# A change to a kernel

A Trainium2 kernel in raw Bass. Each change is traced through the code before it is run; then its result is given, and at the end why.

## The kernel

This version passes the check below. Parts that the changes do not touch are left out, as marked.

~~~python
from contextlib import ExitStack
from math import prod
import concourse.bass as bass
from concourse import mybir
F32 = mybir.dt.float32
F32R = mybir.dt.float32r
I32 = mybir.dt.int32
ALU = mybir.AluOpType
ACT = mybir.ActivationFunctionType
AX_X = mybir.AxisListType.X
P = 128
BANK = 512
NEG_INF = -1e30
XQ = {1: 0, 2: 1, 7: 2, 6: 3, 4: 4, 5: 5, 3: 6}
WQ = {1: 0, 2: 1, 3: 2, 5: 3, 7: 4, 6: 5, 4: 6}
NP = 7
def cond_resid_kernel(nc, x, fside, shared_gate, prompt_type, Wg, Wu, Wd, Sg, Su, Sd, W1, b1, v, out):
    B, S, D = x.shape
    E, _, F = Wg.shape
    A = W1.shape[1]
    KD = D // P
    NT = S // BANK
    NJ = S // P
    NEXP = E + 1
    FT = F // P
    CHUNK = 4
    PAIR = 2
    LAG = 2
    HB = LAG + 1
    RING = 6
    RAWS = 2
    JB = BANK // D
    NB = NJ // JB
    PIECE = 2
    XA = D + 1
    uses, groups = [], []
    for e in range(E):
        for c in range(FT // CHUNK):
            n0 = len(uses)
            for f in range(CHUNK):
                uses.append((e, c * CHUNK + f))
# ... lines 42 to 55 stand in the diff
    x_dram = x.rearrange("b (h j p) d -> b h p j d", p=P, j=PIECE)
    out_dram = out.rearrange("b (h j p) d -> b h p j d", p=P, j=PIECE)
    with ExitStack() as ctx:
        base = (nc.sbuf_base + 511) // 512 * 512
        cursor = [base]
        def place(name, shape, dt, offset):
            return nc.alloc_sbuf_tensor_at(name, shape, dt, offset=offset)
        def sb(name, shape, dt=F32):
            offset = cursor[0]
            cursor[0] += (prod(shape[1:]) * 4 + 31) // 32 * 32
            return place(name, shape, dt, offset)
        def bank(name):
            return ctx.enter_context(nc.psum_tensor(name, [P, BANK], F32))
        def sem(name):
            return ctx.enter_context(nc.semaphore(name))
        xT = sb("xT", [P, B, KD, S])
        l1_at = []
        xs_hi, xs_lo = [], []
        for b in range(B):
            l1_at.append(cursor[0])
            xs_hi.append(sb(f"xs_hi{b}", [P, NP, BANK], F32R))
            xs_lo.append(sb(f"xs_lo{b}", [P, NP, BANK], F32R))
            cursor[0] = l1_at[b] + 5 * S * 4 + (NJ * XA * 4 + 511) // 512 * 512 + S * 4
        s_tmp = [place(f"s_tmp{n}", [P, BANK], F32, l1_at[n // 2] + (2 * NP + n % 2) * BANK * 4) for n in range(4)]
        raw = sb("raw", [P, RAWS, 8, PAIR * P])
        raw_d = sb("raw_d", [P, RAWS, PAIR, D])
        wd_hi = sb("wd_hi", [P, RING, D], F32R)
        wd_lo = sb("wd_lo", [P, RING, D], F32R)
        wq_hi = sb("wq_hi", [P, RING // 2, NP, P], F32R)
        wq_lo = sb("wq_lo", [P, RING // 2, NP, P], F32R)
        x_at = cursor[0]
        wq_hi2 = sb("wq_hi2", [P, RING // 2, NP, P], F32R)
        wq_lo2 = sb("wq_lo2", [P, RING // 2, NP, P], F32R)
        x_nat = place("x_nat", [P, B, NJ, D], F32, x_at)
        silu0 = sb("silu0", [P, 2, BANK])
        silu1 = sb("silu1", [P, BANK])
        p7_sb = sb("p7_sb", [P, BANK])
        v_part = sb("v_part", [P, BANK])
# ... lines 94 to 100 stand in the diff
        sg = sb("sg", [P, B])
        sg_rest = sb("sg_rest", [P, B])
        gates = sb("gates", [P, B, NEXP])
        ptype_i = sb("ptype_i", [P, B], I32)
        ptype = sb("ptype", [P, B])
        is_pre = sb("is_pre", [P, B])
        is_post = sb("is_post", [P, B])
        w_before = sb("w_before", [P, B])
        w_after = sb("w_after", [P, B])
# ... lines 110 to 113 left out
        W1_sb = sb("W1_sb", [P, KD, A])
# ... lines 115 to 121 left out
        before = sb("before", [P, P])
        after = sb("after", [P, P])
# ... lines 124 to 144 left out
        assert cursor[0] <= nc.sbuf_usable_end
        score, score_self, max_before, qmax, attnT, carry, x1, probT = [], [], [], [], [], [], [], []
        for b in range(B):
            at = l1_at[b]
            for name, where in (("score", score), ("score_self", score_self), ("max_before", max_before),
                                ("qmax", qmax)):
                where.append(place(f"{name}{b}", [P, S], F32, at))
                at += S * 4
            attnT.append(place(f"attnT{b}", [A, S], F32, at))
            at += S * 4
            carry.append(place(f"carry{b}", [NJ, S], F32, at))
            at += S * 4
            x1.append(place(f"x1_{b}", [P, NJ, XA], F32, at))
            probT.append(score_self[b][:].rearrange("p (j q) -> p j q", q=P))
        acc = [[bank(f"acc{d}{t}") for t in range(NT)] for d in range(KD)]
        g_ps = bank("g_ps")
        e_ps = bank("e_ps")
        v_ps = [bank(f"v_ps{i}") for i in range(2)]
        x_loaded = [[sem(f"x_loaded{b}{i}") for i in range(NJ // PIECE)] for b in range(B)]
        gates_loaded = sem("gates_loaded")
        l1_loaded = sem("l1_loaded")
        ones_ready = sem("ones_ready")
        blank_ready = sem("blank_ready")
        warm_done = sem("warm_done")
        ident_ready = sem("ident_ready")
        const_step = sem("const_step")
        gate_step = sem("gate_step")
        xT_done = sem("xT_done")
        xT_copied = sem("xT_copied")
        s_done = [sem(f"s_done{b}") for b in range(B)]
        xs_own = sem("xs_own")
        xs_hi_done = [sem(f"xs_hi_done{b}") for b in range(B)]
        xs_split = [sem(f"xs_split{b}") for b in range(B)]
        staged = [sem(f"staged{s}") for s in range(RAWS)]
        t_step = sem("t_step")
        gu0_hi_done = sem("gu0_hi_done")
        gu0_split = sem("gu0_split")
        gu_hi_done = sem("gu_hi_done")
        gu_split = sem("gu_split")
        d_hi_done = sem("d_hi_done")
        d_split = sem("d_split")
        p_done = {q: sem(f"p{q}_done") for q in range(1, NP + 1)}
# ... lines 187 to 193 left out
        h_done = [sem(f"h_done{t}") for t in range(NT)]
        h_hi_done = [sem(f"h_hi_done{t}") for t in range(NT)]
        h_split = [sem(f"h_split{t}") for t in range(NT)]
        down_done = [sem(f"down_done{t}") for t in range(NT)]
        acc_read = [sem(f"acc_read{t}") for t in range(NT)]
# ... lines 199 to 231 left out
        ATTN = [e_ps, g_ps]
        X1 = [[e_ps, g_ps], [g_ps, e_ps]]
        SCORE = [[e_ps, g_ps], [acc[d][NT - 1] for d in range(KD)]]
        COL = e_ps[:, 0:NJ]
        SUM = [ps[0:NJ, 0:D + 1] for ps in (v_ps[0], acc[0][NT - 1])]
        POOLED = [v_ps[1], v_ps[0], *(acc[d][0] for d in range(KD))]
        def weights(n):
            hi, lo = (wq_hi, wq_lo) if n % RING < RING // 2 else (wq_hi2, wq_lo2)
# ... lines 240 to 271 stand in the diff
            sp.dma_start(W1_sb[:], W1.rearrange("(k p) a -> p k a", p=P)).then_inc(l1_loaded, 16)
            sp.dma_start(b1_sb[:], b1.unsqueeze(1)).then_inc(l1_loaded, 16)
# ... lines 274 to 280 stand in the diff
                    sp.dma_start(out_dram[b, i], x_nat[:, b, i * PIECE:(i + 1) * PIECE, :]).then_inc(stored, 16)
            sp.wait_ge(stored, 16 * B * NJ // PIECE)
        @block.gpsimd
        def _(pool):
            steps = [0]
            t_steps = [0]
            def const(ins):
                steps[0] += 1
                ins.then_inc(const_step, 1)
                pool.wait_ge(const_step, steps[0])
            def t_made(ins):
                t_steps[0] += 1
                ins.then_inc(t_step, 1)
                pool.wait_ge(t_step, t_steps[0])
# ... lines 295 to 299 left out
            def split(src, hi, lo, n, hi_done, hi_count, lo_done):
                nc.gpsimd.tensor_tensor(hi, src, zero[:, 0:1].unsqueeze(2).broadcast_to([P, n, P]),
                                        ALU.add).then_inc(hi_done, 1)
                pool.wait_ge(hi_done, hi_count)
                nc.gpsimd.tensor_tensor(lo, src, hi.bitcast(F32), ALU.subtract).then_inc(lo_done, 1)
            def combine(s, cols):
                w = raw[:, s, :, cols]
                n = cols.stop - cols.start
                t_made(nc.gpsimd.tensor_tensor(w[:, 4:6, :], w[:, 1:4:2, :],
                                               w[:, 0:1, :].broadcast_to([P, 2, n]), ALU.subtract))
                t_made(nc.gpsimd.tensor_tensor(w[:, 6, :], w[:, 3, :], w[:, 4, :], ALU.add))
                t_made(nc.gpsimd.tensor_tensor(w[:, 7, :], w[:, 2, :], w[:, 6, :], ALU.subtract))
            def split_d(n):
                s, j = n // PAIR % RAWS, n % PAIR
                if n >= RING:
                    pool.wait_ge(down_done[1], final_group[n - RING] + 1)
                nc.gpsimd.tensor_tensor(wd_hi[:, n % RING, :], raw_d[:, s, j, :], zero[:, 0:1].broadcast_to([P, D]),
                                        ALU.add).then_inc(d_hi_done, 1)
                pool.wait_ge(d_hi_done, n + 1)
                nc.gpsimd.tensor_tensor(wd_lo[:, n % RING, :], raw_d[:, s, j, :], wd_hi[:, n % RING, :].bitcast(F32),
                                        ALU.subtract).then_inc(d_split, 1)
            def split_tile(n):
                s, j = n // PAIR % RAWS, n % PAIR
                cols = slice(j * P, (j + 1) * P)
                hi, lo = weights(n)
                w = raw[:, s, :, cols]
                if j == 0:
                    pool.wait_ge(staged[s], (n // PAIR // RAWS + 1) * 3 * 16)
                if n == 0:
                    split(w[:, 1:3, :], hi[:, 0:2, :], lo[:, 0:2, :], 2, gu0_hi_done, 1, gu0_split)
                    combine(s, cols)
                    split(w[:, 3:8, :], hi[:, 2:NP, :], lo[:, 2:NP, :], NP - 2, gu_hi_done, 1, gu_split)
                else:
                    if n == 1:
# ... lines 334 to 344 stand in the diff
                    const(nc.gpsimd.affine_select(out=m[:], in_=ones[:], compare_op=ALU.is_gt, fill=0.0, base=0,
                                                  pattern=[[sign, P]], channel_multiplier=-sign))
                for m, sign in ((blk_before, 1), (blk_after, -1)):
                    const(nc.gpsimd.affine_select(out=m[:], in_=ones[0:NJ, 0:NJ], compare_op=ALU.is_gt, fill=0.0,
                                                  base=0, pattern=[[sign, NJ]], channel_multiplier=-sign))
                const(nc.gpsimd.affine_select(out=eye[:], in_=ones[:, 0:NJ * NJ].rearrange("p (i j) -> p i j", j=NJ),
                                              compare_op=ALU.is_equal, fill=0.0, base=0,
                                              pattern=[[1, NJ], [-1, NJ]], channel_multiplier=0))
                const(nc.gpsimd.iota(pos_i[:], pattern=[[P, NJ]], base=0, channel_multiplier=1))
                const(nc.gpsimd.tensor_copy(pos[:], pos_i[:]))
            def flags():
                pool.wait_ge(l1_loaded, 4 * 16)
                const(nc.gpsimd.tensor_scalar(v_rep[:], ones[0:A, :], v_sb[:, 0:1], None, ALU.mult))
# ... lines 358 to 360 left out
                const(nc.gpsimd.tensor_scalar(w_before[:], is_post[:], -1.0, 1.0, ALU.mult, ALU.add))
                const(nc.gpsimd.tensor_scalar(w_after[:], is_pre[:], -1.0, 1.0, ALU.mult, ALU.add))
                const(nc.gpsimd.tensor_tensor(w_self[:], is_pre[:], is_post[:], ALU.add))
                for flag, w in ((f_before, w_before), (f_after, w_after), (f_self, w_self)):
                    const(nc.gpsimd.tensor_scalar(flag[:], w[:], 1.0, -NEG_INF, ALU.subtract, ALU.mult))
                const(nc.gpsimd.tensor_tensor(cnt_slope[:], w_before[:], w_after[:], ALU.subtract))
                const(nc.gpsimd.tensor_scalar(cnt_rest[:], w_after[:], float(S - 1), None, ALU.mult))
                const(nc.gpsimd.tensor_tensor(cnt_rest[:], cnt_rest[:], w_self[:], ALU.add))
            def masks(b):
                one = slice(b, b + 1)
                const(nc.gpsimd.tensor_scalar(cnt[:, b, :], pos[:], cnt_slope[:, one], cnt_rest[:, one],
                                              ALU.mult, ALU.add))
                const(nc.gpsimd.tensor_scalar(mask[:, b, :], ident[:], w_self[:, one], None, ALU.mult))
                for m, w in ((before, w_before), (after, w_after)):
                    const(nc.gpsimd.tensor_scalar(mask_part[:], m[:], w[:, one], None, ALU.mult))
                    const(nc.gpsimd.tensor_tensor(mask[:, b, :], mask[:, b, :], mask_part[:], ALU.add))
                const(nc.gpsimd.tensor_scalar(blk_mask[:, b, :], blk_before[:], w_before[0:NJ, one], None, ALU.mult))
                const(nc.gpsimd.tensor_scalar(blk_part[:], blk_after[:], w_after[0:NJ, one], None, ALU.mult))
                const(nc.gpsimd.tensor_tensor(blk_mask[:, b, :], blk_mask[:, b, :], blk_part[:], ALU.add))
                for m in (mask[:, b, :], blk_mask[:, b, :]):
                    const(nc.gpsimd.tensor_scalar(m, m, 1.0, -NEG_INF, ALU.subtract, ALU.mult))
            EXTRA = {12: constants, 16: flags, 20: lambda: masks(0), 24: lambda: masks(1)}
            for n in range(NU):
# ... lines 384 to 386 left out
            assert steps[0] == CONST_STEPS
            for b in range(B):
                pool.wait_ge(p_done[3], end_of_b[b] + 1)
                nc.gpsimd.memset(x1[b][:, :, D:XA], 1.0).then_inc(x1_ones, 1)
                pool.wait_ge(dve_l1, DVE_L1["qmax", b])
                nc.gpsimd.tensor_tensor(carry[b][:].rearrange("i (j p) -> i j p", p=P),
                                        blk_mask[:, b, :].unsqueeze(2).broadcast_to([NJ, NJ, P]),
                                        qmax[b][0:NJ, :].rearrange("i (j p) -> i j p", p=P),
# ... lines 395 to 419 stand in the diff
                if i >= 2:
                    act.wait_ge(h_done[0], i - 1)
                nc.scalar.activation(silu0[:, i % 2, :], g_ps[:], ACT.Silu).then_inc(silu0_done, 1)
            def keep_p7(i):
                act.wait_ge(p_done[7], i + 1)
                if i:
                    act.wait_ge(up1_done, i)
                nc.scalar.activation(p7_sb[:], e_ps[:], ACT.Copy).then_inc(p7_copied, 1)
            def keep_v(i):
                act.wait_ge(p_done[6], i + 1)
                if i:
                    act.wait_ge(gate1_done, i)
                nc.scalar.activation(v_part[:], v_ps[i % 2][:], ACT.Copy).then_inc(v_copied, 1)
            def gate_second(i):
                act.wait_ge(gate1_done, i + 1)
                if i:
                    act.wait_ge(h_done[1], i)
                nc.scalar.activation(silu1[:], gate1[:], ACT.Silu).then_inc(silu1_done, 1)
            def round_h(t, i):
# ... lines 439 to 445 stand in the diff
                                     bias=b1_sb[:, 0:1]).then_inc(tanh_done, 1)
            def copy_score(b, t):
                act.wait_ge(score_done, b * NT + t + 1)
                nc.scalar.activation(score[b][:, t * BANK:(t + 1) * BANK], SCORE[b][t][:],
                                     ACT.Copy).then_inc(score_copied, 1)
            def copy_self(b, t):
                nc.scalar.activation(score_self[b][:, t * BANK:(t + 1) * BANK], SCORE[b][t][:], ACT.Identity,
                                     bias=f_self[:, b:b + 1]).then_inc(self_copied, 1)
            def copy_col(b):
                act.wait_ge(col_done, 1)
                nc.scalar.activation(score_col[:, b, :], COL, ACT.Copy).then_inc(col_ready, 1)
            def copy_x1(b, *banks):
                for n in banks:
                    act.wait_ge(x1_done, b * NB + n + 1)
                    nc.scalar.activation(x1[b][:, n * JB:(n + 1) * JB, 0:D],
                                         X1[b][n % 2][:].rearrange("p (j d) -> p j d", d=D),
                                         ACT.Copy).then_inc(x1_copied, 1)
# ... lines 463 to 465 left out
            def copy_sum(b):
                act.wait_ge(sum_done, b + 1)
                nc.scalar.activation(blk_sum[:, b, :], SUM[b], ACT.Copy).then_inc(sum_copied, 1)
# ... lines 469 to 473 left out
            def exp_probs(b, blocks):
                act.wait_ge(dve_l1, DVE_L1["parg", b])
                act.wait_ge(col_ready, b + 1)
                for j in blocks:
                    nc.scalar.activation(probT[b][:, j, :], probT[b][:, j, :], ACT.Exp,
                                         bias=score_col[:, b, j:j + 1]).then_inc(prob_done, 1)
            def first_bank(k):
                if k == 0:
                    tanh(0, 0)
                elif k == 1:
                    copy_score(0, 0)
                    copy_self(0, 0)
                elif k in (2, 3):
                    copy_x1(0, 2 * (k - 2))
            def second_bank(k):
                if k == 0:
                    tanh(0, 1)
                elif k == 1:
                    copy_score(0, 1)
# ... lines 493 to 523 stand in the diff
            exp_probs(0, range(NJ))
            copy_sum(0)
            for t in range(NT):
                tanh(1, t)
            for t in range(NT):
                copy_score(1, t)
            for t in range(NT):
                copy_self(1, t)
            copy_x1(1, 0)
            copy_col(1)
            copy_x1(1, 1, 2, 3)
            exp_blocks(1)
            copy_sum(1)
            exp_probs(1, range(HEAD))
            exp_carry(1)
            exp_probs(1, range(HEAD, NJ))
# ... lines 540 to 556 stand in the diff
                    dve.wait_ge(xs_split[0], NP)
                if q == 7:
                    ins = nc.vector.tensor_tensor(dst, a11, a21, ALU.subtract)
                elif q == 5:
                    ins = nc.vector.scalar_tensor_tensor(out=dst, in0=a21, scalar=-1.0, in1=a22,
# ... lines 562 to 592 stand in the diff
                return gates[:, b, e:e + 1]
            def second_gate(i):
                dve.wait_ge(p_done[4], i + 1)
                dve.wait_ge(v_copied, i + 1)
                if i:
                    dve.wait_ge(silu1_done, i)
                nc.vector.tensor_tensor(gate1[:], e_ps[:], v_part[:], ALU.add).then_inc(gate1_done, 1)
            def second_up(i):
                dve.wait_ge(p_done[5], i + 1)
                dve.wait_ge(p7_copied, i + 1)
                nc.vector.tensor_tensor(up1[:], v_ps[i % 2][:], p7_sb[:], ALU.add).then_inc(up1_done, 1)
            def hidden_second(i):
# ... lines 605 to 623 stand in the diff
                half = slice(t * BANK, (t + 1) * BANK)
                dve.wait_ge(down_done[t], i + 1)
                for d in range(KD):
                    nc.vector.tensor_tensor(xT[:, b, d, half], acc[d][t][:], xT[:, b, d, half],
                                            ALU.add).then_inc(acc_read[t], 1)
            counted = [0]
            def step_done(name, b, ins):
                counted[0] += 1
                assert DVE_L1[name, b] == counted[0], (name, b)
                ins.then_inc(dve_l1, 1)
# ... lines 634 to 640 left out
            def max_scan_before(b):
                sc = score[b]
                dve.wait_ge(score_copied, NT * (b + 1))
                if b == 0:
                    dve.wait_ge(col_ready, 1)
                step_done("before", b, nc.vector.tensor_tensor_scan(
                    max_before[b][:, 1:S], sc[:, 0:S - 1], sc[:, 0:S - 1], NEG_INF, ALU.max, ALU.max))
            def max_scan_after(b):
                sc = score[b]
                step_done("after", b, nc.vector.tensor_tensor_scan(
                    qmax[b][:, S - 2::-1], sc[:, S - 1:0:-1], sc[:, S - 1:0:-1], NEG_INF, ALU.max, ALU.max))
            def max_join_before(b):
                after_step("before", b)
                dve.wait_ge(self_copied, NT * (b + 1))
                step_done("max1", b, nc.vector.scalar_tensor_tensor(
                    out=score_self[b][:], in0=max_before[b][:], scalar=f_before[:, b:b + 1],
                    in1=score_self[b][:], op0=ALU.add, op1=ALU.max))
            def max_join_after(b):
                after_step("max1", b)
                step_done("qmax", b, nc.vector.scalar_tensor_tensor(
                    out=qmax[b][:], in0=qmax[b][:], scalar=f_after[:, b:b + 1],
                    in1=score_self[b][:], op0=ALU.add, op1=ALU.max))
            def prob_args(b):
                after_step("qmax", b)
                step_done("parg", b, nc.vector.tensor_tensor(
                    probT[b], mask[:, b, :].unsqueeze(1).broadcast_to([P, NJ, P]),
                    qmax[b][:].rearrange("p (j q) -> p j q", q=P), ALU.subtract))
            def block_maxima(b):
                dve.wait_ge(score_copied, NT * (b + 1))
# ... lines 670 to 672 left out
                step_done("diag", b, nc.vector.tensor_tensor(
                    blk_max_diag[:, b, :], blk_max[0:NJ, b, :], ident[0:NJ, 0:NJ], ALU.mult))
                after_step("diag", b)
                step_done("blkcol", b, nc.vector.tensor_reduce(
                    blk_max_col[:, b:b + 1], blk_max_diag[:, b, :], AX_X, ALU.add))
                dve.wait_ge(col_ready, b + 1)
                step_done("earg", b, nc.vector.tensor_tensor(
                    e_blk[:, b, :], score_col[:, b, :], blk_max[:, b, :], ALU.subtract))
            def score_columns(b):
                products = max_before[b][:].rearrange("p (j l) -> p j l", l=P)
                dve.wait_ge(score_copied, NT * (b + 1))
                step_done("colprod", b, nc.vector.tensor_tensor(
                    products, score[b][:].rearrange("p (j l) -> p j l", l=P),
                    ident[:].unsqueeze(1).broadcast_to([P, NJ, P]), ALU.mult))
                after_step("colprod", b)
                nc.vector.tensor_reduce(score_col[:, b, :], products, AX_X, ALU.add).then_inc(col_ready, 1)
            def block_weights(b):
                dve.wait_ge(e_done, b + 1)
                step_done("ediag", b, nc.vector.tensor_tensor(
                    e_diag[:, b], e_blk[:, b, :].unsqueeze(2).broadcast_to([P, NJ, NJ]), eye[:], ALU.mult))
            def finish(b, blocks):
                for j in blocks:
                    ps = POOLED[j % len(POOLED)]
                    dve.wait_ge(pool_done, b * NJ + j + 1)
                    step_done(f"den{j}", b, nc.vector.tensor_tensor(den[:, b, j:j + 1], ps[:, D:D + 1],
                                                                    cnt[:, b, j:j + 1], ALU.mult))
# ... lines 699 to 701 left out
                    nc.vector.scalar_tensor_tensor(out=x_nat[:, b, j, :], in0=ps[:, 0:D],
                                                   scalar=rden[:, b, j:j + 1], in1=x1[b][:, j, 0:D],
                                                   op0=ALU.mult, op1=ALU.add).then_inc(out_done, 1)
            def second_layer(k):
# ... lines 706 to 709 left out
                elif k == 3:
                    max_scan_before(0)
                elif k == 4:
                    max_scan_after(0)
                elif k == 5:
                    max_join_before(0)
                    max_join_after(0)
                    prob_args(0)
                    block_maxima(0)
            for i in range(NG):
# ... lines 720 to 743 stand in the diff
            finish(0, range(HEAD))
            block_maxima(1)
            max_ends(1)
            max_scan_before(1)
            max_scan_after(1)
            block_weights(1)
            max_join_before(1)
            max_join_after(1)
            prob_args(1)
            finish(0, range(HEAD, NJ))
            finish(1, range(NJ))
        @block.tensor
        def _(pe):
            def transpose_x(b, *halves):
# ... lines 758 to 765 stand in the diff
                            mm = nc.tensor.transpose(acc[k][t][:, j * P:(j + 1) * P],
                                                     x_nat[:, b, t * n + j, k * P:(k + 1) * P], ident[:])
                        mm.then_inc(xT_done, 1)
            def keep_busy(n):
                for k in range(n):
                    nc.tensor.matmul(v_ps[k % 2][:], blank[:, 0:P], blank[:], start=True, stop=True)
            def three_pass(ps, w_hi, w_lo, a_hi, a_lo, start, stop):
                nc.tensor.matmul(ps, w_hi, a_hi, start=start, stop=False, skip_group_check=True)
                nc.tensor.matmul(ps, w_lo, a_hi, start=False, stop=False, skip_group_check=True)
                return nc.tensor.matmul(ps, w_hi, a_lo, start=False, stop=stop, skip_group_check=True)
            def product(q, i, ps, start):
                b, n = groups[i][:2]
                if i == first_of_b[b]:
                    pe.wait_ge(xs_split[b], XQ[q] + 1)
                hi, lo = weights(n)
                three_pass(ps[:], hi[:, WQ[q], :], lo[:, WQ[q], :], xs_hi[b][:, XQ[q], :], xs_lo[b][:, XQ[q], :],
                           start, True).then_inc(p_done[q], 1)
            def gate_start(i):
                n = groups[i][1]
                if n == 0 and i == 0:
                    pe.wait_ge(gu0_split, 1)
                elif i == first_group[n]:
                    pe.wait_ge(gu_split, n + 1)
# ... lines 789 to 796 left out
            def p7(i):
                if i == 0:
                    pe.wait_ge(gu_split, 1)
# ... lines 800 to 804 left out
            def p6(i):
                product(6, i, v_ps[i % 2], False)
# ... lines 807 to 809 left out
            def p5(i):
                pe.wait_ge(v_copied, i + 1)
                product(5, i, v_ps[i % 2], False)
            def p3(i):
                pe.wait_ge(up1_done, i + 1)
                product(3, i, v_ps[i % 2], False)
            def down(t, i):
                b, n, first, end = groups[i]
                if i == first_group[n]:
                    pe.wait_ge(d_split, n + 1)
                if first and acc_before[i]:
                    pe.wait_ge(acc_read[t], KD * acc_before[i])
                elif first:
                    pe.wait_ge(xT_copied, B * KD * NT)
                pe.wait_ge(h_split[t], i + 1)
                for d in range(KD):
                    cols = slice(d * P, (d + 1) * P)
                    mm = three_pass(acc[d][t][:], wd_hi[:, n % RING, cols], wd_lo[:, n % RING, cols],
                                    h_hi[t][:, i % HB, :], h_lo[t][:, i % HB, :], first, end)
                mm.then_inc(down_done[t], 1)
            def attn(b, t):
                pe.wait_ge(acc_read[t], KD * acc_of_b[b])
                for k in range(KD):
                    mm = nc.tensor.matmul(ATTN[t][0:A, :], W1_sb[:, k, :],
                                          xT[:, b, k, t * BANK:(t + 1) * BANK], start=k == 0, stop=k == KD - 1)
                mm.then_inc(attn_done, 1)
            def score_row(b, t):
                pe.wait_ge(tanh_done, b * NT + t + 1)
                nc.tensor.matmul(SCORE[b][t][:], v_rep[:], attnT[b][:, t * BANK:(t + 1) * BANK],
# ... lines 839 to 844 left out
            def transpose_x1(b, *banks):
                for n in banks:
                    if n >= 2:
                        pe.wait_ge(x1_copied, b * NB + n - 1)
                    for j in range(JB):
                        for k in range(KD):
                            tok = (n * JB + j) * P
                            mm = nc.tensor.transpose(X1[b][n % 2][:, j * D + k * P:j * D + (k + 1) * P],
                                                     xT[:, b, k, tok:tok + P], ident[:])
# ... lines 854 to 862 left out
            def pooled(b, blocks):
                for j in blocks:
# ... lines 865 to 872 left out
                for j in blocks:
# ... lines 874 to 879 left out
            def first_bank(k):
# ... lines 881 to 884 left out
                elif k == 1:
                    score_row(0, 0)
                elif k in (2, 3):
                    transpose_x1(0, 2 * (k - 2))
            def second_bank(k):
                if k in range(4):
                    pe.wait_ge(silu0_done, L1_AT + k + 2)
                if k == 0:
                    attn(0, 1)
                elif k == 1:
                    score_row(0, 1)
# ... lines 896 to 917 stand in the diff
                if i + 1 < NG:
                    gate_end(i + 1)
                p3(i)
                if i + 1 < NG:
                    p7(i + 1)
                    p6(i + 1)
                if i >= LAG:
                    down(1, i - LAG)
                second_bank(i - L1_AT)
            for t in range(NT):
                down(t, NG - LAG)
            block_sums(0)
            for t in range(NT):
                down(t, NG - 1)
            pe.wait_ge(sum_copied, 1)
            pe.wait_ge(h_done[0], NG)
            pooled(0, range(HEAD))
            for t in range(NT):
                attn(1, t)
            pooled(0, range(HEAD, HEAD + 1))
            for t in range(NT):
# ... lines 939 to 945 left out
            pe.wait_ge(self_copied, B * NT)
# ... lines 947 to 952 left out
def kernel(**inputs):
# ... lines 954 to 958 left out
    for name in _INS:
        a = np.ascontiguousarray(inputs[name])
        arrays[f"in_{name}"] = a
        args.append(nc.dram_tensor(f"in_{name}", a.shape, mybir.dt.from_np(a.dtype), kind="ExternalInput").ap())
    args.append(nc.dram_tensor("out_x", inputs["x"].shape, F32, kind="ExternalOutput").ap())
    cond_resid_kernel(nc, *args)
    return run_bass_kernel_spmd(nc, [arrays], core_ids=[0]).results[0]["out_x"]
~~~

## The check

Each version is built for the chip and then run in the instruction-level simulator with its race detector on. The run must end, and the outputs must be finite and agree with the reference within bounds. A version can fail by a data race, a semaphore race, a deadlock, NaN or inf, wrong values, a read of memory that it has not written, or a refusal by the build. The simulator fills memory that was never written with NaN and refuses most reads of bytes that still belong to an earlier tile.

## Change 1, to the kernel above

~~~diff
--- before.py
+++ after.py
@@ -42,14 +42,25 @@
             for b in range(B):
                 for f in range(CHUNK):
                     groups.append((b, n0 + f, f == 0, f == CHUNK - 1))
+    n0 = len(uses)
+    for f in (*range(FT), *range(FT - RING)):
+        uses.append((E, f))
     for b in range(B):
         for f in range(FT):
-            uses.append((E, f))
-            groups.append((b, len(uses) - 1, f == 0, f == FT - 1))
+            groups.append((b, n0 + f + b * (FT - RING), f == 0, f == FT - 1))
     NU, NG = len(uses), len(groups)
     final_group = [max(i for i, g in enumerate(groups) if g[1] == n) for n in range(NU)]
     first_group = [min(i for i, g in enumerate(groups) if g[1] == n) for n in range(NU)]
     first_of_b = [min(i for i, g in enumerate(groups) if g[0] == b) for b in range(B)]
+    round_at = {}
+    for n in range(2, NU):
+        at = n - 2
+        if n >= CHUNK:
+            at = max(first_group[n] - 7 + n % CHUNK, max(round_at) + 1)
+        if n >= RING:
+            at = max(at, final_group[n - RING])
+        assert at <= first_group[n] - 2 and at not in round_at
+        round_at[at] = n
     end_of_b = [max(i for i, g in enumerate(groups) if g[0] == b) for b in range(B)]
     acc_before = [sum(g[3] for g in groups[:i]) for i in range(NG)]
     acc_of_b = [acc_before[end_of_b[b]] + 1 for b in range(B)]
@@ -94,7 +105,7 @@
         gate1 = sb("gate1", [P, BANK])
         up1 = sb("up1", [P, BANK])
         blank = place("blank", [P, BANK], F32R, cursor[0])
-        h = [sb(f"h{t}", [P, BANK]) for t in range(NT)]
+        h1 = sb("h1", [P, BANK])
         h_hi = [sb(f"h_hi{t}", [P, HB, BANK], F32R) for t in range(NT)]
         h_lo = [sb(f"h_lo{t}", [P, HB, BANK], F32R) for t in range(NT)]
         probs = sb("probs", [P, B, E])
@@ -240,32 +251,34 @@
             return hi[:, n % RING % (RING // 2)], lo[:, n % RING % (RING // 2)]
         CONST_STEPS = 2 + 2 + 1 + 1 + 1 + 7 + 3 + 3 + B * (2 + 4 + 3 + 2)
         SQ = {7: 0, 5: 1, 6: 2, 3: 3}
+        BLOCK = {1: (0, 0), 2: (0, 1), 4: (1, 1)}
         def x_source(b, q):
             if q in SQ:
                 return s_tmp[SQ[q]][:]
-            t, k = {1: (0, 0), 2: (0, 1), 4: (1, 1)}[q]
-            return xT[:, b, k, t * BANK:(t + 1) * BANK]
+            t, k = BLOCK[q]
+            return xT[:, b, k, t * BANK:(t + 1) * BANK] if b else acc[k][t][:]
+        def h_of(t, i):
+            return h1[:] if t else v_ps[i % 2][:]
         block = ctx.enter_context(nc.Block())
+        def load_pair(queue, m):
+            e, f = uses[m * PAIR]
+            g, u, d = (Wg[e], Wu[e], Wd[e]) if e < E else (Sg, Su, Sd)
+            s, cols = m % RAWS, slice(f * P, (f + PAIR) * P)
+            queue.dma_start(raw[:, s, 1:3, :],
+                            g[:, cols].rearrange("(k p) f -> p k f", p=P)).then_inc(staged[s], 16)
+            queue.dma_start(raw[:, s, 0:4:3, :],
+                            u[:, cols].rearrange("(k p) f -> p k f", p=P)).then_inc(staged[s], 16)
+            queue.dma_start(raw_d[:, s, :, :],
+                            d[cols, :].rearrange("(j p) d -> p j d", p=P)).then_inc(staged[s], 16)
         @block.sync
         def _(sp):
             def load_x(b, t):
                 n = NJ // PIECE // NT
                 for i in range(t * n, (t + 1) * n):
                     sp.dma_start(x_nat[:, b, i * PIECE:(i + 1) * PIECE, :], x_dram[b, i]).then_inc(x_loaded[b][i], 16)
-            def load_pair(m):
-                e, f = uses[m * PAIR]
-                g, u, d = (Wg[e], Wu[e], Wd[e]) if e < E else (Sg, Su, Sd)
-                s, cols = m % RAWS, slice(f * P, (f + PAIR) * P)
-                sp.dma_start(raw[:, s, 1:3, :],
-                             g[:, cols].rearrange("(k p) f -> p k f", p=P)).then_inc(staged[s], 16)
-                sp.dma_start(raw[:, s, 0:4:3, :],
-                             u[:, cols].rearrange("(k p) f -> p k f", p=P)).then_inc(staged[s], 16)
-                sp.dma_start(raw_d[:, s, :, :],
-                             d[cols, :].rearrange("(j p) d -> p j d", p=P)).then_inc(staged[s], 16)
-            load_x(0, 0)
-            load_pair(0)
-            load_x(0, 1)
-            load_pair(1)
+            for t in range(NT):
+                load_x(0, t)
+            load_pair(sp, 1)
             for t in range(NT):
                 load_x(1, t)
             sp.dma_start(ptype_i[:], prompt_type.unsqueeze(0).broadcast_to([P, B])).then_inc(l1_loaded, 16)
@@ -274,7 +287,7 @@
             sp.dma_start(v_sb[:], v.unsqueeze(1)).then_inc(l1_loaded, 16)
             for m in range(RAWS, NU // PAIR):
                 sp.wait_ge(d_split, (m - RAWS + 1) * PAIR)
-                load_pair(m)
+                load_pair(sp, m)
             for b in range(B):
                 for i in range(NJ // PIECE):
                     sp.wait_ge(out_done, b * NJ + (i + 1) * PIECE)
@@ -334,11 +347,8 @@
                         combine(s, cols)
                     elif j == 0:
                         combine(s, slice(0, PAIR * P))
-                    if n >= RING:
-                        pool.wait_ge(p_done[3], final_group[n - RING] + 1)
-                    elif n >= RING // 2:
-                        pool.wait_ge(xT_done, B * KD * NT)
-                    split(w[:, 1:8, :], hi, lo, NP, gu_hi_done, n + 1, gu_split)
+                    pool.wait_ge(gu_hi_done, n + 1)
+                    nc.gpsimd.tensor_tensor(lo, w[:, 1:8, :], hi.bitcast(F32), ALU.subtract).then_inc(gu_split, 1)
                 split_d(n)
             def constants():
                 for m, sign in ((before, 1), (after, -1)):
@@ -395,25 +405,34 @@
                                         ALU.subtract).then_inc(carry_arg, 1)
         @block.scalar
         def _(act):
+            load_pair(act, 0)
             act.dma_start(probs[:], fside.unsqueeze(0).broadcast_to([P, B, E])).then_inc(gates_loaded, 16)
             act.dma_start(sg[:], shared_gate.unsqueeze(0).broadcast_to([P, B])).then_inc(gates_loaded, 16)
             act.wait_ge(ones_ready, 2)
             nc.scalar.activation(warm[:], zero[:], ACT.Silu).then_inc(warm_done, 1)
-            def copy_xT(b):
-                for t in range(NT):
-                    for k in range(KD):
-                        act.wait_ge(xT_done, (b * NT + t) * KD + k + 1)
-                        nc.scalar.activation(xT[:, b, k, t * BANK:(t + 1) * BANK], acc[k][t][:],
-                                             ACT.Copy).then_inc(xT_copied, 1)
+            def copy_xT(b, *blocks):
+                for t, k in blocks:
+                    act.wait_ge(xT_done, (b * NT + t) * KD + k + 1)
+                    nc.scalar.activation(xT[:, b, k, t * BANK:(t + 1) * BANK], acc[k][t][:],
+                                         ACT.Copy).then_inc(xT_copied, 1)
             def round_x(b, q):
-                src = x_source(b, q)
                 if q in SQ:
                     act.wait_ge(s_done[b], SQ[q] + 1)
-                nc.scalar.activation(xs_hi[b][:, XQ[q], :], src, ACT.Copy).then_inc(xs_hi_done[b], 1)
+                elif b == 0:
+                    act.wait_ge(xT_done, BLOCK[q][0] * KD + BLOCK[q][1] + 1)
+                nc.scalar.activation(xs_hi[b][:, XQ[q], :], x_source(b, q), ACT.Copy).then_inc(xs_hi_done[b], 1)
+            def round_w(n):
+                act.wait_ge(t_step, 3 * (n // PAIR + 2 if n >= PAIR else n + 1))
+                if n >= RING:
+                    act.wait_ge(p_done[3], final_group[n - RING] + 1)
+                elif n >= RING // 2:
+                    act.wait_ge(xT_done, B * KD * NT)
+                s, j = n // PAIR % RAWS, n % PAIR
+                nc.scalar.activation(weights(n)[0], raw[:, s, 1:8, j * P:(j + 1) * P], ACT.Copy).then_inc(gu_hi_done, 1)
             def seed(i):
                 act.wait_ge(p_done[1], i + 1)
                 if i >= 2:
-                    act.wait_ge(h_done[0], i - 1)
+                    act.wait_ge(h_split[0], i - 1)
                 nc.scalar.activation(v_ps[i % 2][:], g_ps[:], ACT.Copy).then_inc(seeded, 1)
             def gate_first(i):
                 act.wait_ge(p_done[2], i + 1)
@@ -439,7 +458,7 @@
                 act.wait_ge(h_done[t], i + 1)
                 if i >= HB:
                     act.wait_ge(down_done[t], i - HB + 1)
-                nc.scalar.activation(h_hi[t][:, i % HB, :], h[t][:], ACT.Copy).then_inc(h_hi_done[t], 1)
+                nc.scalar.activation(h_hi[t][:, i % HB, :], h_of(t, i), ACT.Copy).then_inc(h_hi_done[t], 1)
             def tanh(b, t):
                 act.wait_ge(attn_done, b * NT + t + 1)
                 nc.scalar.activation(attnT[b][:, t * BANK:(t + 1) * BANK], ATTN[t][0:A, :], ACT.Tanh,
@@ -493,31 +512,40 @@
                     copy_self(0, 1)
                 elif k in (2, 3):
                     copy_x1(0, 2 * (k - 2) + 1)
-            copy_xT(0)
-            for q in (7, 6, 4, 5, 3):
-                round_x(0, q)
+            round_x(0, 1)
+            copy_xT(0, (0, 0))
+            round_x(0, 2)
+            copy_xT(0, (1, 1))
+            round_x(0, 7)
             seed(0)
+            round_x(0, 6)
+            round_x(0, 4)
+            round_x(0, 5)
+            round_x(0, 3)
             gate_first(0)
-            copy_xT(1)
+            copy_xT(0, (0, 1), (1, 0))
             keep_p7(0)
             keep_v(0)
+            round_w(1)
+            copy_xT(1, (0, 0), (0, 1), (1, 0), (1, 1))
+            ROUND_X1 = {1: (1, 2, 7), 2: (6, 4, 5), 3: (3,)}
             for i in range(NG):
+                if i + 1 < NG:
+                    seed(i + 1)
                 gate_second(i)
                 if i + 1 < NG:
-                    seed(i + 1)
+                    gate_first(i + 1)
                 round_h(1, i)
                 first_bank(i - L1_AT)
                 if i + 1 < NG:
-                    gate_first(i + 1)
                     keep_p7(i + 1)
+                round_h(0, i)
+                if i + 1 < NG:
                     keep_v(i + 1)
-                if i == 1:
-                    for q in (1, 2, 7):
-                        round_x(1, q)
-                elif i == 2:
-                    for q in (6, 4, 5, 3):
-                        round_x(1, q)
-                round_h(0, i)
+                if i in round_at:
+                    round_w(round_at[i])
+                for q in ROUND_X1.get(i, ()):
+                    round_x(1, q)
                 second_bank(i - L1_AT)
             exp_blocks(0)
             exp_carry(0)
@@ -540,17 +568,12 @@
         @block.vector
         def _(dve):
             nc.vector.memset(blank[:].bitcast(F32), 0.0).then_inc(blank_ready, 1)
-            dve.wait_ge(gates_loaded, 2 * 16)
-            nc.vector.tensor_scalar(sg_rest[:], sg[:], -1.0, 1.0, ALU.mult, ALU.add).then_inc(gate_step, 1)
-            dve.wait_ge(gate_step, 1)
-            for b in range(B):
-                nc.vector.tensor_scalar(gates[:, b, 0:E], probs[:, b, :], sg_rest[:, b:b + 1], None,
-                                        ALU.mult).then_inc(gate_step, 1)
-                nc.vector.tensor_copy(gates[:, b, E:NEXP], sg[:, b:b + 1]).then_inc(gate_step, 1)
             def half_of(b, t, k):
                 return xT[:, b, k, t * BANK:(t + 1) * BANK]
             def combine_x(b, q):
                 a11, a12, a21, a22 = (half_of(b, t, k) for t in range(NT) for k in range(KD))
+                if b == 0:
+                    a12, a21 = acc[1][0][:], acc[0][1][:]
                 s1n, s2 = s_tmp[SQ[5]][:], s_tmp[SQ[6]][:]
                 dst = s_tmp[SQ[q]][:]
                 if b:
@@ -562,31 +585,39 @@
                                                          op0=ALU.mult, op1=ALU.subtract)
                 elif q == 6:
                     dve.wait_ge(s_done[b], SQ[5] + 1)
-                    ins = nc.vector.scalar_tensor_tensor(out=dst, in0=s1n, scalar=-1.0, in1=a11,
+                    ins = nc.vector.scalar_tensor_tensor(out=dst, in0=s1n, scalar=-1.0,
+                                                         in1=acc[0][0][:] if b == 0 else a11,
                                                          op0=ALU.mult, op1=ALU.subtract)
                 else:
                     dve.wait_ge(s_done[b], SQ[6] + 1)
                     ins = nc.vector.tensor_tensor(dst, a12, s2, ALU.subtract)
                 ins.then_inc(s_done[b], 1)
-            def round_first(q):
-                nc.vector.tensor_copy(xs_hi[0][:, XQ[q], :], x_source(0, q)).then_inc(xs_own, 1)
-            def rest_x(b, q, hi_ready):
-                dve.wait_ge(*hi_ready)
+            def rest_x(b, q):
+                dve.wait_ge(xs_hi_done[b], XQ[q] + 1)
                 nc.vector.tensor_tensor(xs_lo[b][:, XQ[q], :], x_source(b, q),
                                         xs_hi[b][:, XQ[q], :].bitcast(F32), ALU.subtract).then_inc(xs_split[b], 1)
-            for n, q in enumerate((1, 2)):
-                dve.wait_ge(xT_copied, n + 1)
-                round_first(q)
-                rest_x(0, q, (xs_own, n + 1))
-            dve.wait_ge(xT_copied, KD * NT)
+            rest_x(0, 1)
+            rest_x(0, 2)
+            dve.wait_ge(xT_done, KD + 1)
+            dve.wait_ge(xT_copied, 1)
             combine_x(0, 7)
+            dve.wait_ge(xT_copied, 2)
             combine_x(0, 5)
-            rest_x(0, 7, (xs_hi_done[0], 1))
             combine_x(0, 6)
+            rest_x(0, 7)
             combine_x(0, 3)
-            for n, q in enumerate((6, 4, 5, 3)):
-                rest_x(0, q, (xs_hi_done[0], n + 2))
+            for q in (6, 4, 5, 3):
+                rest_x(0, q)
+            dve.wait_ge(gates_loaded, 2 * 16)
+            nc.vector.tensor_scalar(sg_rest[:], sg[:], -1.0, 1.0, ALU.mult, ALU.add).then_inc(gate_step, 1)
+            dve.wait_ge(gate_step, 1)
+            for b in range(B):
+                nc.vector.tensor_scalar(gates[:, b, 0:E], probs[:, b, :], sg_rest[:, b:b + 1], None,
+                                        ALU.mult).then_inc(gate_step, 1)
+                nc.vector.tensor_copy(gates[:, b, E:NEXP], sg[:, b:b + 1]).then_inc(gate_step, 1)
             dve.wait_ge(gate_step, 1 + 2 * B)
+            COMBINE_X1 = {0: (7, 5), 1: (6, 3)}
+            REST_X1 = {1: (1, 2, 7), 2: (6, 4, 5), 3: (3,)}
             def gate_of(i):
                 b, n = groups[i][:2]
                 e = uses[n][0]
@@ -605,19 +636,17 @@
                 dve.wait_ge(silu1_done, i + 1)
                 dve.wait_ge(up1_done, i + 1)
                 if i:
-                    dve.wait_ge(h_hi_done[1], i)
-                nc.vector.scalar_tensor_tensor(out=h[1][:], in0=silu1[:], scalar=gate_of(i), in1=up1[:],
+                    dve.wait_ge(h_split[1], i)
+                nc.vector.scalar_tensor_tensor(out=h1[:], in0=silu1[:], scalar=gate_of(i), in1=up1[:],
                                                op0=ALU.mult, op1=ALU.mult).then_inc(h_done[1], 1)
             def hidden_first(i):
                 dve.wait_ge(silu0_done, i + 1)
                 dve.wait_ge(p_done[3], i + 1)
-                if i:
-                    dve.wait_ge(h_hi_done[0], i)
-                nc.vector.scalar_tensor_tensor(out=h[0][:], in0=silu0[:, i % 2, :], scalar=gate_of(i),
+                nc.vector.scalar_tensor_tensor(out=v_ps[i % 2][:], in0=silu0[:, i % 2, :], scalar=gate_of(i),
                                                in1=v_ps[i % 2][:], op0=ALU.mult, op1=ALU.mult).then_inc(h_done[0], 1)
             def rest_h(t, i):
                 dve.wait_ge(h_hi_done[t], i + 1)
-                nc.vector.tensor_tensor(h_lo[t][:, i % HB, :], h[t][:], h_hi[t][:, i % HB, :].bitcast(F32),
+                nc.vector.tensor_tensor(h_lo[t][:, i % HB, :], h_of(t, i), h_hi[t][:, i % HB, :].bitcast(F32),
                                         ALU.subtract).then_inc(h_split[t], 1)
             def add_acc(t, i):
                 b = groups[i][0]
@@ -720,24 +749,20 @@
                 second_gate(i)
                 second_up(i)
                 second_layer(i - L1_AT)
-                hidden_second(i)
                 if i > LAG and groups[i - LAG - 1][3]:
                     add_acc(1, i - LAG - 1)
-                rest_h(1, i)
+                hidden_second(i)
                 if i >= LAG and groups[i - LAG][3]:
                     add_acc(0, i - LAG)
+                hidden_first(i)
+                rest_h(1, i)
+                rest_h(0, i)
                 if i == 0:
                     dve.wait_ge(xT_copied, B * KD * NT)
-                    for q in (7, 5, 6, 3):
-                        combine_x(1, q)
-                elif i == 1:
-                    for n, q in enumerate((1, 2, 7)):
-                        rest_x(1, q, (xs_hi_done[1], n + 1))
-                elif i == 2:
-                    for n, q in enumerate((6, 4, 5, 3)):
-                        rest_x(1, q, (xs_hi_done[1], n + 4))
-                hidden_first(i)
-                rest_h(0, i)
+                for q in COMBINE_X1.get(i, ()):
+                    combine_x(1, q)
+                for q in REST_X1.get(i, ()):
+                    rest_x(1, q)
             block_weights(0)
             add_acc(0, NG - 1)
             add_acc(1, NG - 1)
@@ -758,8 +783,6 @@
                 n = NJ // NT
                 for t in halves:
                     for k in range(KD):
-                        if b:
-                            pe.wait_ge(xT_copied, ((b - 1) * NT + t) * KD + k + 1)
                         for j in range(n):
                             if k == 0 and j % PIECE == 0:
                                 pe.wait_ge(x_loaded[b][(t * n + j) // PIECE], 16)
@@ -896,22 +919,24 @@
                 elif k in (2, 3):
                     transpose_x1(0, 2 * (k - 2) + 1)
             pe.wait_ge(blank_ready, 1)
-            keep_busy(8)
+            keep_busy(12)
             pe.wait_ge(ident_ready, 1)
             transpose_x(0, *range(NT))
-            keep_busy(12)
+            keep_busy(4)
             gate_start(0)
             gate_end(0)
-            transpose_x(1, *range(NT))
             p7(0)
             p6(0)
+            pe.wait_ge(xT_copied, KD * NT)
+            pe.wait_ge(xs_split[0], NP)
+            transpose_x(1, *range(NT))
             for i in range(NG):
                 if i == L1_AT:
                     pe.wait_ge(const_step, CONST_STEPS)
                 p4(i)
-                p5(i)
                 if i + 1 < NG:
                     gate_start(i + 1)
+                p5(i)
                 if i >= LAG:
                     down(0, i - LAG)
                 first_bank(i - L1_AT)
~~~

### Trace

1. The diff, in order.
 - Tables: shared uses become `(*range(FT), *range(FT - RING))`; new `round_at`.
 - SBUF: `h` shrinks to `h1`; `h_of(0,i)` is `v_ps[i % 2]`.
 - `x_source(0,q)` reads `acc[k][t]`.
 - `load_pair` takes a queue; pair 0 goes to the ACT queue.
 - Pool: hi rounding of n≥1 moves to ACT `round_w`; Pool keeps lo.
 - ACT: split `copy_xT`, new startup order, new loop order, `seed` waits `h_split[0]`.
 - DVE: `round_first` removed, combines read PSUM, gates later, loop reordered.
 - PE: `xT_copied` waits in `transpose_x` replaced by two waits before `transpose_x(1, ...)`; `gate_start(i+1)` before `p5(i)`.

2. Sizes. KD=NT=B=2, so D=256, S=1024, NJ=8. F and E are not printed; FT must be at least RING for the new index. With FT=8 as the working case and E=4: n0=32, NU=42, NG=80. Batch 0 uses 32..39 in groups 64..71; batch 1 uses 34..41 in groups 72..79, columns 2..7,0,1. All eight are covered once, and `f == 0`/`f == FT - 1` still mark first and last. Pairs stay aligned because n0 is even.

3. Do the `round_at` asserts hold? n=2→0, 3→1, 4→2, 5→3, 6→5, 7→7, 8→9. Tail: 32→57, 35→63, 36→max(61,64,62)=64 (limit 66), 37→65 (67), 38→66 (68), 39→67 (69), 40→max(71,68,72)=72 (76), 41→73 (77). No collision, and n rises with trip, so `gu_hi_done` counts in order.

4. Can `round_w` block ACT for ever? It follows `keep_v(at+1)`, which needs p6(at+1), issued after p3(at); its `p_done[3]` wait concerns a group no later than `at`, so that is met. Its `t_step` wait needs Pool past `split_d(n-1)` for even n, hence `down_done[1]` of `final_group[n-7]`. PE reaches `down(1, at-2)` without further ACT help. n=36: final[29]=61 against 62. n=38: 63 against 64. n=12: 13 against 15. All fit.

5. Does `gate_start(first_group[n])` starve on `gu_split`? PE waits in trip first−1; Pool needs down(1, final[n-7]) by trip first−2, so final[n-7] ≤ first−4. n=39: 64 ≤ 67; n=36: 61 ≤ 64; n=41: 72 ≤ 75. For n=1, `round_w(1)` stands before the loop. Satisfied.

6. `t_step` values: use 0 gives 3, use 1 gives 6, then 3 per pair: pair 1 gives 9 = 3*(1+2). `gu_hi_done` has two incrementers: Pool for n=0, ACT later. ACT's first needs `t_step` 6, made after Pool's own wait for 1, so one increment cannot stand in for the other.

7. `raw` reuse: SP waits `d_split` for (m−1)*2; Pool issues `split_d(n)` only after `pool.wait_ge(gu_hi_done, n + 1)`, so ACT's read is over before the DMA overwrites. The hi ring is covered by `p_done[3]`, the x_nat overlap (n=3..5) by `xT_done` 8; Pool's lo inherits both through `gu_hi_done`.

8. h0 in PSUM. `hidden_first` writes `v_ps[i % 2]` in place, fp32, one PSUM tensor input. ACT reads it after `h_done[0]`, DVE again after `h_hi_done[0]`, with h_hi in SBUF as other input. `seed(i)` waits `h_split[0]` ≥ i−1, meaning `rest_h(0, i-2)`, the same bank's last reader. p6 accumulates on the seed: the Trainium skill's PSUM page says engine writes leave the written bits alone, and `keep_busy` (12, then 4) set them on both banks.

9. Tail users of v_ps. `block_sums(0)` writes v_ps[0], last held by group 78; the preceding `down(0, NG - LAG)` waits `h_split[0]` 79. `pooled(0)` follows `down(0, NG-1)`, which waits 80. The old `h_done[0]` wait alone would be too weak, but these cover it.

10. h1: `hidden_second(i)` waits `h_split[1]` ≥ i, after `rest_h(1, i-1)`, itself after ACT's rounding. `blank` aliases h1 exactly (2 KiB); its last reader is a `keep_busy` matmul ahead of p5(0), which `up1_done` implies.

11. Startup indices. Transposes run (0,0),(0,1),(1,0),(1,1). q=1 waits 1 on acc[0][0]; q=2 waits 2 on acc[1][0]; q=4 waits 4 on acc[1][1]. `combine_x(0,7)` waits `xT_done` 3 and copy 1, which is (0,0); q=5 waits copy 2, which is (1,1). Every combine has one PSUM tensor input. ACT and DVE both go 1,2,7,6,4,5,3, matching XQ.

12. Overwriting acc with batch 1: PE waits `xT_copied` 4 and `xs_split[0]` 7. These cover ACT's copies and roundings and DVE's combines and lo splits. ACT reaches copies 3 and 4 after `gate_first(0)`, whose products PE issued earlier; no cycle. The first `down` still waits `xT_copied` 8.

13. Is any pair on one bank unordered? After `round_x(0,1)`, ACT's `copy_xT(0,(0,0))` reads acc[0][0] while `rest_x(0,1)` on DVE, released by `xs_hi_done[0]` 1, reads it too. Both are reads; values and bytes cannot change through order. Yet the skill's PSUM page states that ScalarE-read with VectorE-read on one bank and quadrant raises PSUM_COLLISION on silicon. No line orders them. Whether the simulator's detector counts read against read is not shown.

14. Batch 1 splitting: combines 7,5 in trip 0 and 6,3 in trip 1; ACT rounds 1,2,7 in trip 1, 6,4,5 in trip 2, 3 in trip 3; DVE rests match. Group 4 products q=1,7 run on PE in trip 3 with `xs_split[1]` already 3 after trip 1; p6(4) needs 4, from trip 2; p3(4) needs 7, from trip 3. `s_tmp` reuse is behind `xs_split[0]` NP.

15. Loop order: ACT `seed(i+1)` needs p1(i+1), now before `p5(i)`; `gate_first(i+1)` needs p2 in `gate_end`, behind `down(0,i-2)` whose `h_split` is from trip i−2. `rest_h(0,i)` needs `round_h(0,i)`, behind p7(i+1), behind p3(i), behind `up1_done`; DVE supplied that already. Second-bank readers of g_ps against the earlier `gate_start` depend on left-out lines; the old intervening `v_copied` wait did not cover them either, since ACT issued `keep_v` before that trip's `second_bank`.

16. Weighing: every value dependency, ring reuse and wait cycle traced is met. The riskiest access is the shared read of acc[0][0] in step 13, a pair of reads without a write; the riskiest new write, `v_ps` by `hidden_first`, is closed by `act.wait_ge(h_split[0], i - 1)`. A pass is forecast, with a bank-conflict report as the chief alternative.

Verdict before the run: it passes the check (chance of passing: 71 in 100).

### Result

The version failed with a data race.

~~~text
PsumBankConflict: PSUM bank conflict (core 0): DVE READ(acc00) and the earlier Activation READ(acc00) both use PSUM bank 0, partitions 0-31, and nothing orders them: the earlier instruction is Activation instruction #8 and engine DVE is only synchronized with Activation instructions through #7.
Prior Instruction I-1131 : ACT Activation wait:S[xT_done]>=1 out=[dt.float32@xT_49_set:[[4096, 128], [1, 512]]] in=[dt.float32@acc00_set:[[512, 128], [1, 512]], 0, 1, 0] func=ActivationFunctionType.Copy  update:S[xT_copied]++1
Current Instruction I-4475 : DVE TensorTensor wait:S[xs_hi_done0]>=1 out=[dt.float32r@xs_lo0_51_set:[[3584, 128], [1, 512]]] in=[dt.float32@acc00_set:[[512, 128], [1, 512]], dt.float32@xs_hi0_50_set:[[3584, 128], [1, 512]]] op=AluOpType.subtract  update:S[xs_split0]++1
~~~

## Trying a fix

Step 13 found it: `rest_x(0, 1)`, released by `xs_hi_done[0]` at 1, reads `acc[0][0]` while `copy_xT(0, (0, 0))`, Activation #8 in the message, may still read that bank. The repair makes DVE wait for `xT_copied` 1 before that first subtraction.

~~~diff
--- before.py
+++ after.py
@@ -597,8 +597,8 @@
                 nc.vector.tensor_tensor(xs_lo[b][:, XQ[q], :], x_source(b, q),
                                         xs_hi[b][:, XQ[q], :].bitcast(F32), ALU.subtract).then_inc(xs_split[b], 1)
+            dve.wait_ge(xT_copied, 1)
             rest_x(0, 1)
             rest_x(0, 2)
             dve.wait_ge(xT_done, KD + 1)
-            dve.wait_ge(xT_copied, 1)
             combine_x(0, 7)
             dve.wait_ge(xT_copied, 2)
~~~

The first `xT_copied` increment belongs to the copy itself, which needs only `xT_done` 1, so the moved wait orders the pair without a cycle. The later ACT reads of `acc[1][0]` and `acc[0][1]` follow `round_x(0, 3)`, which waits for `s_done[0]` 4, after every combine. The earlier stop may still hide a conflict in the loop over `g_ps` or `e_ps`, where left-out waits matter. A pass is likelier than not. Chance of passing: 83 in 100.

The patched version passed the check.

The run reported no second fault, the loop over `g_ps` and `e_ps` included, though some waits of that loop are not printed; the patched version was not run on a chip. The patch cures the fault: moving `dve.wait_ge(xT_copied, 1)` adds no wait and orders the two reads. It gives up the overlap of `rest_x(0, 1)` with that copy and keeps the whole change. Issuing the copy ahead of `round_x(0, 1)` on ACT would be another place to mend.

## Why change 1 failed

The deciding rule is in the Trainium skill's PSUM page and the message: two engines on one bank and quadrant need an order, reads against reads included.

A chip would be harmed too if the reads overlap, which is likely as each comes directly after the same rounding (not run): the page reports mostly wrong data for colliding readers.

In the kernel before the change, `x_source` read `xT` in SBUF, and at startup only ACT's copies read `acc`.

The trace in hindsight. Step 13 went wrong. It found the exact pair and the missing order, then excused it: "Both are reads; values and bytes cannot change through order." The page it cited says otherwise: colliding readers mostly get wrong data. Its remark "Whether the simulator's detector counts read against read is not shown" was true of the text printed before the run, but the page already names such an unordered pair as an error on the chip, so a failure was the safer forecast. Step 16 then ranked it below a pass as "a pair of reads without a write".

Step 11 checked `xT_done` counts and operand inputs there but not which ACT read of the bank came after the wait.

Recounting the `round_at` trips in steps 3 and 4 gives the same numbers for the assumed E and FT.

To carry over. When a change lets two of TensorE, ScalarE and VectorE use one PSUM bank, list each engine's accesses to it, reads included. Check that a wait orders any two from different engines that touch the same 32-partition quadrant, because two reads can collide just as a read and a write can.
